# A change to a kernel

A Trainium2 kernel in raw Bass. Each change is traced through the code before it is run; then its result is given, and at the end why.

## The inputs

The reference program's inputs, by name, type and shape:

~~~text
L0_attn_x: float32 [2, 2048, 256]
L0_attn_Wq: float32 [256, 256]
L0_attn_bq: float32 [256]
L0_attn_Wk: float32 [256, 256]
L0_attn_bk: float32 [256]
L0_attn_Wv: float32 [256, 256]
L0_attn_bv: float32 [256]
L0_attn_Wo: float32 [256, 256]
L0_attn_bo: float32 [256]
L0_ffn_wqkv: float32 [2, 256, 1536]
L0_ffn_q_scale: float32 [2, 64]
L0_ffn_k_scale: float32 [2, 64]
L0_ffn_wo: float32 [2, 512, 256]
L0_ffn_ln_g: float32 [2, 256]
L0_ffn_ln_b: float32 [2, 256]
L0_ffn_w1: float32 [2, 256, 1364]
L0_ffn_b1: float32 [2, 1364]
L0_ffn_w2: float32 [2, 682, 256]
L0_ffn_b2: float32 [2, 256]
~~~

## The kernel

This version passes the check below. Parts that the changes do not touch are left out, as marked.

~~~python
from contextlib import ExitStack
import concourse.bass as bass
import numpy as np
from concourse import mybir
F32 = mybir.dt.float32
BF16 = mybir.dt.bfloat16
F32R = mybir.dt.float32r
ACT = mybir.ActivationFunctionType
ALU = mybir.AluOpType
AX = mybir.AxisListType
P = 128
B, T, C = 2, 2048, 256
NT = B * T // P
TB = T // P
H1, D1 = 16, 16
NH = B * H1
NC = C // P
# ... lines 18 to 23 left out
        nc.gpsimd.affine_select(out=ident[:], in_=ident[:], compare_op=ALU.not_equal, fill=1.0,
                                base=0, pattern=[[-1, P]], channel_multiplier=1).then_inc(made, 1)
# ... lines 26 to 30 left out
        self.t, self.skipped, self.turn = t, skipped, turn
        self.tiles = tiles
    def exists(self, d):
        return 0 <= self.t + self.skipped + d < self.tiles
    def layer(self, d):
        return (self.t + self.skipped + d) // NT
    def first(self, d):
        return self.turn is None and (self.t + self.skipped + d) % NT < 2
# ... lines 39 to 41 left out
    def tile(self, d):
        return (self.t + self.skipped + d) % 2 * TB + self.position(d)
    def slot(self, d, n=4):
        return (self.t + d) % n
# ... lines 46 to 58 left out
    def on(self, sem, per_step, when=lambda step: True):
        self.sems[sem.name] = (sem, per_step, when)
        self.fallen[sem.name] = 0
        return sem
    def upto(self, sem, count):
        self.eng.wait_ge(sem, count - self.fallen[sem.name])
    def fall(self, steps):
        for sem, per_step, when in self.sems.values():
# ... lines 67 to 71 left out
    t, skipped = segments[0][0], 0
    for first, steps, turns in segments:
# ... lines 74 to 85 left out
GROUP = 4
QKV_LEAD = 4
def project_phase(nc, ins, x_sb, V1, qk_dram, ident, identb):
    with ExitStack() as ctx:
        sb = lambda n, s, d=F32: ctx.enter_context(nc.sbuf_tensor(n, s, d))
        ps = lambda n, s, d=F32: ctx.enter_context(nc.psum_tensor(n, s, d))
        sem = nc.alloc_semaphore
# ... lines 93 to 100 left out
        stats = sb("stats0", [P, 4, 6])
        mv = sb("mv0", [P, 4, 2])
        rstd = sb("rstd0", [P, 4])
# ... lines 104 to 122 left out
        stats_made, mv_made, var_made, rstd_made, nmr_made = (sem(f"{n}0_made") for n in ("stats", "mv", "var", "rstd", "nmr"))
# ... lines 124 to 133 left out
        exists = lambda v: 0 <= v < NT
# ... lines 135 to 152 left out
        def _(dve):
            for t in steps:
# ... lines 155 to 188 left out
                if exists(t - 2):
                    v = t - 2
                    g, at = v // GROUP, v % GROUP
# ... lines 192 to 253 left out
        def _(act):
# ... lines 255 to 258 left out
            for t in steps:
# ... lines 260 to 272 left out
                if exists(t):
# ... lines 274 to 278 left out
                    nc.scalar.copy(V1[:, b * H1:(b + 1) * H1, t % TB, :], psV[:, s, 0:C].rearrange("p (h d) -> p h d", h=H1)).then_inc(v_copied, 1)
                if exists(t - 2):
                    v = t - 2
                    g, at = v // GROUP, v % GROUP
# ... lines 283 to 285 left out
                    nc.scalar.copy(hiT[:, g % 2, :, at * P:(at + 1) * P], psR[:, v % 2].rearrange("p (c t) -> p c t", c=4)).then_inc(qkT_rounded, 1)
SPLIT_ROWS = 3 * D1
SCORE_ROWS = SPLIT_ROWS + 2
SECOND = P // 2
BLOCKS = T // 512
# ... lines 291 to 294 left out
VW = 32
HALF = 256
LEAD = 5
AHEAD = BLOCKS * (TB + LEAD) - 1
# ... lines 299 to 312 stand in the diff
        nc.gpsimd.affine_select(out=mask_sb[:, keys], in_=mask_sb[:, keys], compare_op=ALU.is_ge, fill=NO_KEY,
# ... lines 314 to 320 stand in the diff
        sem = nc.alloc_semaphore
        q_stack = sb("q_stack", [P, BODY, T], F32R)
        k_stack = sb("k_stack", [P, BODY, T], F32R)
        v_ones = sb("v_ones", [P, BODY, TB, VW])
# ... lines 325 to 337 left out
        for_max_loaded, for_scores_loaded, rows_loaded = ([sem(f"{name}_loaded{slot}") for slot in range(BODY)] for name in ("for_max", "for_scores", "rows"))
# ... lines 339 to 419 left out
        def _(pool):
# ... lines 421 to 430 left out
            def split_max_and_v(r, slot, n):
                pool.wait_ge(maxima_taken, r + 1)
                chain(nc.gpsimd.tensor_copy(m_parts[:, 0:TB].bitcast(F32R), head_max[:, slot]))
                nc.gpsimd.tensor_tensor(out=m_parts[:, TB:2 * TB], in0=head_max[:, slot], in1=m_parts[:, 0:TB], op=ALU.subtract).then_inc(m_parts_made, 1)
                nc.gpsimd.tensor_copy(v_ones[:, slot, :, 0:D1], V1[:, n]).then_inc(v_made, 1)
            def head(r, n, left):
                if left > 1:
                    pool.wait_ge(raw_loaded, 16 * (r + 1))
                    nc.gpsimd.tensor_copy(raw_hi[:], raw[:]).then_inc(raw_rounded, 1)
                    pool.wait_ge(raw_rounded, r + 1)
                    nc.gpsimd.tensor_tensor(out=raw_lo[:], in0=raw[:], in1=raw_hi[:], op=ALU.subtract).then_inc(raw_split, 1)
                if left > 0:
# ... lines 443 to 449 stand in the diff
            def ring_unit():
                if len(ring["last"]) == UNITS:
                    pe.wait_ge(*ring["last"].pop(0))
                ring["item"] += 1
                return (ring["item"] - 1) % UNITS
# ... lines 455 to 457 left out
            def score_for_max(r, tile, block_of_keys, begun=None):
# ... lines 459 to 462 left out
                rows = slice(SECOND, SECOND + SPLIT_ROWS)
# ... lines 464 to 476 left out
            def score(r, s, j):
                item = BLOCKS * (TB * r + s) + j
# ... lines 479 to 510 left out
            def step(r, d, s, left, first=False):
# ... lines 512 to 541 left out
        def _(act):
# ... lines 543 to 546 left out
            def exponentiate(r, s, j):
                item = BLOCKS * (TB * r + s) + j
# ... lines 549 to 569 left out
        def _(dve):
# ... lines 571 to 582 left out
            def write_output(r, n, unit):
                next_item()
                item = aux[:, unit, 0].rearrange("p (c j d) -> p c j d", c=4, j=4)
# ... lines 586 to 608 left out
def output_phase(nc, ins, x_sb, QO, ident, x1_dram, load_weights):
    with ExitStack() as ctx:
        sb = lambda n, s, d=F32: ctx.enter_context(nc.sbuf_tensor(n, s, d))
        ps = lambda n, s, d=F32: ctx.enter_context(nc.psum_tensor(n, s, d))
        sem = nc.alloc_semaphore
# ... lines 614 to 617 left out
        oT = sb("oT2", [P, 4, C])
        y_normed = sb("y_normed", [P, 4, C])
        stats = sb("stats2", [P, 2, 4, 6])
        mv = sb("mv2", [P, 2, 4, 2])
        var_eps = sb("var_eps2", [P, 2, 4])
        minus_half = sb("minus_half2", [P, 1])
        rstd = sb("rstd2", [P, 2, 4])
# ... lines 625 to 630 left out
        stats_made, mv_made, var_made, rstd_made, nmr_made = ([sem(f"{x}2{j}_made") for j in range(2)] for x in ("stats", "mv", "var", "rstd", "nmr"))
# ... lines 632 to 677 left out
        def _(act):
            w = Waiter(act)
            w.on(oT_in_psum, 1), w.on(nmr_made[0], 1), w.on(nmr_made[1], 1)
            def normalise(dst, src, j, s, made):
                nc.scalar.activation(dst, src, ACT.Identity, bias=nmr[:, j, s:s + 1], scale=rstd[:, j, s:s + 1]).then_inc(made, 1)
            for st in walk(w, OUT_SEGMENTS, NT):
# ... lines 684 to 693 left out
                if st.exists(-5):
                    w.upto(nmr_made[1], st.t - 4)
                    normalise(x_sb[:, st.tile(-5), :], x1_sb[:, (st.t - 5) % 2, st.position(-5), :], 1, st.slot(-5), x1_normed)
# ... lines 697 to 728 left out
LAYERS = 2
FIRST, SECOND_OF_PAIR = 0, 1
H2, D2 = 8, 64
INNER = H2 * D2
HID = 682
HW = HID // P
HR = P // 2
HC = HW + 1
# ... lines 737 to 742 left out
PAIR = 2 * P
QKV = "kqv"
PLACES, LAYER_COLUMNS = {}, 0
for _name, _columns in (("k", NC * INNER), ("q", NC * INNER), ("v", NC * INNER), ("wo", INNER // P * C), ("w1", NC * W1_CHUNKS * P), ("w2", HC * C)):
    PLACES[_name] = (LAYER_COLUMNS, _columns)
# ... lines 748 to 764 stand in the diff
def here(step, d, of_pair):
    return step.exists(d) and of_pair in (None, step.tile_of_pair(0))
def hidden_stage(step):
    return -2 if step.tile_of_pair(0) == FIRST else 0
def last_layer(d):
    return lambda step: step.exists(d) and step.layer(d) == LAYERS - 1
def nth_last(step, d):
    before = sum((turns - 1) * steps for first, steps, turns in SEGMENTS if turns and first < NT)
    return step.t + before + d - (LAYERS - 1) * NT
def starts_layer(step, d):
    at = step.t + step.skipped + d
    return at // NT if step.turn is None and at in (0, NT) else None
def item_counts():
    ready, freed, n = {}, {}, {"ready": {"act": 0, "dve": 0}, "freed": {"act": 0, "dve": 0, "pool": 0}}
    t, skipped = SEGMENTS[0][0], 0
    for first, steps, turns in SEGMENTS:
        for _ in range(steps):
            step = Step(t, skipped, None, LAYERS * NT)
# ... lines 783 to 794 left out
class Weights:
    def __init__(self, nc, ctx):
        sb = lambda n, s, d=F32: ctx.enter_context(nc.sbuf_tensor(n, s, d))
        sem = nc.alloc_semaphore
# ... lines 799 to 814 left out
    def load_split(self, sp, split_dram, tiles, loaded, name, l):
        at, n = PLACES[name]
        shape = tiles[0].shape[1:]
        for part, tile in enumerate(tiles):
            source = split_dram[part, :, l * LAYER_COLUMNS + at:l * LAYER_COLUMNS + at + n]
            sp.dma_start(tile.bitcast(F32), source.rearrange("p (k n) -> p k n", k=shape[0])).then_inc(loaded, 16)
    def load_wqkv(self, sp, split_dram, i, l):
        self.load_split(sp, split_dram, [tile[:, i] for tile in self.wqkv], self.wqkv_loaded[i], QKV[i], l)
    def load_wo(self, sp, split_dram, l):
        self.load_split(sp, split_dram, [tile[:] for tile in self.wo], self.wo_loaded, "wo", l)
    def load_w1(self, sp, split_dram, l):
        self.load_split(sp, split_dram, [tile[:] for tile in self.w1], self.w1_loaded, "w1", l)
    def load_w2(self, sp, split_dram, l):
        self.load_split(sp, split_dram, [tile[:] for tile in self.w2], self.w2_loaded, "w2", l)
    def load(self, sp, ins, split_dram):
# ... lines 830 to 833 left out
        self.load_w2(sp, split_dram, 0)
        sp.dma_start(self.cos[:], ins["cos2"].rearrange("(t p) (a d) -> p t a d", p=P, a=2)).then_inc(self.loaded_dve, 16)
        sp.dma_start(self.sin[:], ins["sin2"].rearrange("(t p) (a d) -> p t a d", p=P, a=2)).then_inc(self.loaded_pool, 16)
        for name, tile, loaded in (("qk_scale", self.qk_scale, self.loaded_dve), ("b2", self.b2, self.loaded_pool)):
            sp.dma_start(tile[:], ins[name].partition_broadcast(P)).then_inc(loaded, 16)
# ... lines 839 to 845 stand in the diff
        (wqkv_hi, wqkv_lo), (wo_hi, wo_lo), (w1_hi, w1_lo), (w2_hi, w2_lo) = weights.wqkv, weights.wo, weights.w1, weights.w2
        qks_sb, cos_sb, sin_sb, b2_sb = weights.qk_scale, weights.cos, weights.sin, weights.b2
        lng_sb, lnb_sb, b1_sb, b1_dve = weights.ln_g, weights.ln_b, weights.b1, weights.b1_dve
        def buffers_in(space):
# ... lines 850 to 853 left out
                used[0] += n
                assert used[0] <= space.shape[1]
                names = "abcd"[:len(shape)]
                return view.rearrange(f"p ({' '.join(names)}) -> p {' '.join(names)}", **dict(zip(names, shape)))
# ... lines 858 to 863 stand in the diff
        carry_hi, carry_lo = sb("carry_hi", [P, 4, 1], F32R), sb("carry_lo", [P, 4, 1], F32R)
        squares = in_free(2, INNER)
        qk = in_free(2, INNER)
        qk_cos = in_free(2, INNER)
# ... lines 868 to 875 left out
        qT = sb("qT3", [P, 4, P])
        kT = sb("kT3", [P, 2, 2, 4, P])
# ... lines 878 to 882 left out
        PT = sb("PT3", [P, 4, 2, 2, P])
        oT_hi, oT_lo = sb("oT3_hi", [P, 4, P], F32R), sb("oT3_lo", [P, 4, P], F32R)
        x_mid = in_free(4, C)
        stats = sb("stats3", [P, 2, 6])
        mv = sb("mv3", [P, 2])
        var_eps = sb("var_eps3", [P, 1])
        rstd = sb("rstd3", [P, 1])
# ... lines 890 to 894 left out
        hn = sb("hn3", [P, 2, C])
        hT = sb("hT3", [P, NC, PAIR])
        hT_hi, hT_lo = sb("hT3_hi", [P, NC, PAIR], F32R), sb("hT3_lo", [P, NC, PAIR], F32R)
        act_hi, act_lo = sb("act3_hi", [P, HC, PAIR], F32R), sb("act3_lo", [P, HC, PAIR], F32R)
# ... lines 899 to 904 left out
        by_act, by_dve, by_pool = sem("read_by_act"), sem("read_by_dve"), sem("hidden_split_by_pool")
        ready_sem, freed_sem = {"act": for_act, "dve": for_dve}, {"act": by_act, "dve": by_dve, "pool": by_pool}
        loaded_act, loaded_dve, loaded_pool = weights.loaded_act, weights.loaded_dve, weights.loaded_pool
        wqkv_loaded, wo_loaded, w1_loaded, w2_loaded = weights.wqkv_loaded, weights.wo_loaded, weights.w1_loaded, weights.w2_loaded
# ... lines 909 to 914 stand in the diff
        cos_made, rot_made = sem("cos3_made"), sem("rot3_made")
        max_made, exps_made, rsums_made = sem("max3_made"), sem("exps3_made"), sem("rsums3_made")
        hstats_made, hmv_made, hrstd_made = sem("hstats_made"), sem("hmv_made"), sem("hrstd_made")
        gate_made, hidden_made, hidden_rounded = sem("gate_made"), sem("hidden_made"), sem("hidden_rounded")
        x_b2_made, norm2_floor, var_made = sem("x_b2_made"), sem("norm2_floor_made"), sem("var3_made")
        xT_rounded, oT_rounded, hT_rounded = sem("xT_rounded"), sem("oT_rounded"), sem("hT_rounded")
        fstats_made, fmv_made, fvar_made, frstd_made, fnmr_made = (sem(f"{x}_made") for x in ("fstats", "fmv", "fvar", "frstd", "fnmr"))
        last_x_written, x_normed, x_summed, out_stored = (sem(n) for n in ("last_x_written", "x_normed", "x_summed", "out_stored"))
# ... lines 923 to 925 left out
        of_second = lambda step: step.tile_of_pair(0) == SECOND_OF_PAIR
        def pieces_of(st):
            first = 3 if st.tile_of_pair(0) == FIRST else 0
            return [(p, slice(0, P if p < HW else HR)) for p in range(first, first + 3)]
# ... lines 930 to 947 stand in the diff
                        w.upto(x_summed, n - X1_SLOTS + 1)
                    sp.dma_start(x1_ring[:, slot], x1_dram[:, st.tile(-4)]).then_inc(x1_loaded[slot], 16)
                if last_layer(-5)(st):
                    w.upto(x_summed, nth_last(st, -5) + 1)
                    sp.dma_start(out_tiles[:, st.tile(-5)], x_sb[:, st.tile(-5)]).then_inc(out_stored, 16)
            sp.wait_ge(out_stored, 16 * NT)
        @block.gpsimd
        def _(pool):
            w = Waiter(pool)
            w.on(norm2_made, 2), w.on(hmv_made, 1)
            w.on(norm2_floor, 2), w.on(var_made, 1), w.on(qk_copied, 2)
            w.on(hidden_made, 3), w.on(hidden_rounded, 3)
            w.on(sin_table_made, 1, lambda step: step.exists(2) and step.tile_of_pair(2) == 0)
            w.on(fmv_made, 1, last_layer(-4)), w.on(fvar_made, 1, last_layer(-4)), w.on(x_normed, 1, last_layer(-5))
            for slot in range(X1_SLOTS):
# ... lines 963 to 968 stand in the diff
                by_half = lambda a: a.rearrange("p a (s d) -> p a s d", s=2)
                for table, source, scales, made in ((cos_table, cos_sb, qks_sb, cos_table_made), (sin_table, sin_sb, qks_swapped, sin_table_made)):
                    nc.gpsimd.tensor_tensor(out=by_half(table[:, place]), in0=source[:, position].unsqueeze(2).to_broadcast([P, 2, 2, D2 // 2]),
                                            in1=by_half(scales[:, layer]), op=ALU.mult).then_inc(made, 1)
            pool.wait_ge(scales_made, 2)
            for st in walk(w, SEGMENTS, LAYERS * NT):
                t = st.t
                if st.exists(0):
                    w.upto(hmv_made, t + 1)
                    nc.gpsimd.tensor_scalar(var_eps[:], mv[:, 1:2], EPS, None, ALU.add).then_inc(var_made, 1)
                    w.upto(var_made, t + 1)
                    nc.gpsimd.tensor_tensor(out=rstd[:], in0=var_eps[:], in1=minus_half[:, 0:1], op=ALU.pow).then_inc(hrstd_made, 1)
                    nc.gpsimd.tensor_tensor(out=x_sb[:, st.tile(0), :], in0=x_mid[:, st.slot(0)], in1=b2_sb[:, st.layer(0)], op=ALU.add).then_inc(x_b2_made, 1)
                if st.exists(3):
                    nc.gpsimd.tensor_copy(x_stage[:, st.slot(3, 2)], x_sb[:, st.tile(3), :]).then_inc(x_staged, 1)
# ... lines 984 to 998 left out
                if st.exists(hidden_stage(st)):
                    for j in range(3):
                        piece, rows = pieces_of(st)[j]
                        w.upto(hidden_made, 3 * (t - 1) + j + 1)
                        nc.gpsimd.tensor_copy(act_hi[rows, piece], act_full[rows, j]).then_inc(hidden_rounded, 1)
                        w.upto(hidden_rounded, 3 * (t - 1) + j + 1)
                        nc.gpsimd.tensor_tensor(out=act_lo[rows, piece], in0=act_full[rows, j], in1=act_hi[rows, piece], op=ALU.subtract).then_inc(by_pool, 1)
                if last_layer(-4)(st):
                    n = nth_last(st, -4)
                    w.upto(fmv_made, n + 1)
                    nc.gpsimd.tensor_scalar(fvar_eps[:], fmv[:, st.slot(-4), 1:2], EPS, None, ALU.add).then_inc(fvar_made, 1)
                    w.upto(fvar_made, n + 1)
                    nc.gpsimd.tensor_tensor(out=frstd[:, st.slot(-4)], in0=fvar_eps[:], in1=minus_half[:, 0:1], op=ALU.pow).then_inc(frstd_made, 1)
                if last_layer(-5)(st):
# ... lines 1013 to 1015 left out
                    nc.gpsimd.tensor_tensor(out=x_tile, in0=x_tile, in1=x1_ring[:, st.slot(-5, X1_SLOTS)], op=ALU.add).then_inc(x_summed, 1)
# ... lines 1017 to 1019 left out
        def _(pe):
            w = Waiter(pe)
            w.on(by_act, len(FREES["act"])), w.on(by_pool, 3)
# ... lines 1023 to 1033 stand in the diff
            def end(instruction, name):
                instruction.then_inc(ready_sem[READY_FOR[name]], 1)
            def project(st, name, out):
                i = QKV.index(name)
                for k in range(NC):
                    for n, (x_part, w_part) in enumerate(((xT_hi, wqkv_hi), (xT_hi, wqkv_lo), (xT_lo, wqkv_hi))):
                        last = nc.tensor.matmul(out[:], x_part[:, st.slot(2, 2), k * P:(k + 1) * P], w_part[:, i, k],
                                                start=(k == 0 and n == 0), stop=(k == NC - 1 and n == 2))
                end(last, name)
            def summands(pieces, begins):
# ... lines 1044 to 1052 stand in the diff
            for st in walk(w, SEGMENTS, LAYERS * NT):
                t = st.t
                if st.exists(1):
                    read("qT", t + 1)
                    read("kT", t + 1)
                    blocks = st.key_blocks(1)
                    n_keys = P * len(blocks)
                    for both in ((0, 1), (2, 3)):
                        outs = [begin(f"S{j}", t + 1) for j in both]
                        for u in range(2):
                            for j, out in zip(both, outs):
                                h = PAIRS[j][u]
                                rows = slice(h % 2 * D2, (h % 2 + 1) * D2)
                                at = 2 * u * P + blocks[0] * P
                                last = nc.tensor.matmul(out[:, at:at + n_keys].rearrange("p (b k) -> p b k", k=P), qT[rows, h // 2, :],
# ... lines 1068 to 1080 stand in the diff
                    for n, name in enumerate(("k", "q")):
                        if layer_begun is not None:
                            pe.wait_ge(wqkv_loaded[n], 32 * (layer_begun + 1))
                        project(st, name, begin(name, t + 2))
# ... lines 1085 to 1096 left out
                if st.exists(1):
                    for j in range(4):
                        read(f"normed{j // 2}", t + 1)
                        out = begin(f"PT{j}", t + 1)
                        for u in range(2):
                            for kb in st.key_blocks(1):
                                last = nc.tensor.transpose(out[:, (2 * u + kb) * P:(2 * u + kb + 1) * P], probs[:, j, u, kb * P:(kb + 1) * P], ident[:])
                        end(last, f"PT{j}")
                if st.exists(2):
                    if layer_begun is not None:
# ... lines 1107 to 1113 stand in the diff
                            last = nc.tensor.transpose(out[:, k * PAIR + i * P:k * PAIR + (i + 1) * P], hn[:, i, k * P:(k + 1) * P], ident[:])
                    end(last, "hT")
                if st.exists(1):
                    for j in range(4):
# ... lines 1118 to 1164 left out
        @block.scalar
        def _(act):
            w = Waiter(act)
            w.on(for_act, 1, lambda step: sum(r == "act" and here(step, d, of_pair) for _, d, r, _, of_pair in ITEMS)), w.on(max_made, 4)
# ... lines 1169 to 1174 stand in the diff
            for st in walk(w, SEGMENTS, LAYERS * NT):
                t = st.t
                if st.exists(1):
                    for j in range(4):
# ... lines 1179 to 1183 left out
                if st.exists(2):
                    for a, name in ((1, "k"), (0, "q")):
                        src = item(name, t + 2)
                        nc.scalar.copy(qk[:, a], src[:]).then_inc(qk_copied, 1)
                        nc.scalar.activation(squares[:, a], src[:], ACT.Square).then_inc(squares_made, 1)
                if st.exists(1):
                    blocks = slice(st.key_blocks(1)[0], st.key_blocks(1)[-1] + 1)
                    for j in range(4):
                        src = item(f"PT{j}", t + 1).rearrange("p (u b q) -> p u b q", u=2, b=2)
                        nc.scalar.copy(PT[:, j, :, blocks], src[:, :, blocks]).then_inc(by_act, 1)
                if st.exists(2):
                    src = item("v", t + 2)
# ... lines 1196 to 1206 stand in the diff
                if st.exists(hidden_stage(st)):
                    d, layer = hidden_stage(st), st.layer(hidden_stage(st))
                    for j, (piece, _) in enumerate(pieces_of(st)):
                        src = item(f"H{piece}", t + d)
# ... lines 1211 to 1215 left out
                if st.exists(2):
                    src = item("qT", t + 2)
                    nc.scalar.copy(qT[:].rearrange("p c t -> p (c t)"), src[:]).then_inc(by_act, 1)
                    src = item("kT", t + 2)
                    nc.scalar.copy(kT[:, st.slot(2) % 2, st.current(2)].rearrange("p c t -> p (c t)"), src[:]).then_inc(by_act, 1)
                if st.exists(3):
                    src = item("xT", t + 3)
# ... lines 1223 to 1226 left out
                    nc.scalar.copy(xT_hi[:, s, P + 1:], src[:, P:C - 1]).then_inc(xT_rounded, 1)
# ... lines 1228 to 1231 left out
        @block.vector
        def _(dve):
            w = Waiter(dve)
            w.on(for_dve, 1, lambda step: sum(r == "dve" and here(step, d, of_pair) for _, d, r, _, of_pair in ITEMS))
# ... lines 1236 to 1242 stand in the diff
            for l in range(LAYERS):
                nc.vector.tensor_scalar(qks_sb[:, l, 0], qks_sb[:, l, 0], -8.0, None, ALU.mult).then_inc(qscale_made, 1)
            dve.wait_ge(qscale_made, LAYERS)
            nc.vector.tensor_scalar(qks_swapped[:, :, :, 0:D2 // 2], qks_sb[:, :, :, D2 // 2:], -1.0, None, ALU.mult).then_inc(scales_made, 1)
            nc.vector.tensor_copy(qks_swapped[:, :, :, D2 // 2:], qks_sb[:, :, :, 0:D2 // 2]).then_inc(scales_made, 1)
            def item(name, v):
                if READY_FOR[name] == "dve":
                    w.upto(for_dve, ready[name, v])
                return bank(name)
            def mask_and_maximum(st, j):
                src = item(f"S{j}", st.t + 1)
                blocks = st.key_blocks(1)
                n_keys, mask_at = P * len(blocks), P if len(blocks) == 1 or st.current(1) == 0 else 0
                at = blocks[0] * P
# ... lines 1257 to 1261 left out
            def normalise(st, i):
                t = st.t
                both = slice(2 * i, 2 * i + 2)
                w.upto(exps_made, 4 * (t + 1) + 2 * i + 2)
                nc.vector.reciprocal(rsums[:, both], sums[:, both]).then_inc(rsums_made, 1)
                w.upto(rsums_made, 2 * (t + 1) + i + 1)
                blocks = st.key_blocks(1)
                p = probs[:, both, :, blocks[0] * P:(blocks[-1] + 1) * P]
                nc.vector.tensor_tensor(p, p, rsums[:, both].unsqueeze(3).to_broadcast([P, 2, 2, P * len(blocks)]), ALU.mult).then_inc(by_dve, 1)
            def times_cosines(st, n, a, name):
                w.upto(squares_made, 2 * (st.t + 2) + n + 1)
                nc.vector.tensor_tensor(qk_cos[:, a].rearrange("p (h d) -> p h d", d=D2), bank(name)[:].rearrange("p (h d) -> p h d", d=D2),
                                        cos_table[:, st.table(2), a].unsqueeze(1).to_broadcast([P, H2, D2]), ALU.mult).then_inc(by_dve, 1)
            def sum_of_squares(a):
                nc.vector.tensor_reduce(norm2[:, a], squares[:, a].rearrange("p (h d) -> p h d", d=D2), AX.X, ALU.add).then_inc(norm2_made, 1)
            x_pairs = x_sb[:].rearrange("p (b t) c -> p b t c", b=B)
            drained = 0
            for st in walk(w, SEGMENTS, LAYERS * NT):
                t = st.t
                at = None if st.turn is not None else t + st.skipped
                if st.exists(2):
                    w.upto(xT_rounded, t + 3)
                    src, s = bank("xT"), st.slot(2, 2)
                    nc.vector.tensor_copy(xT_lo[:, s, P:P + 1], zero_col[:] if st.first(2) else carry_lo[:, st.slot(0)])
                    nc.vector.tensor_tensor(xT_lo[:, s, 0:P], src[:, 0:P], xT_hi[:, s, 0:P], ALU.subtract)
                    nc.vector.tensor_tensor(carry_lo[:, st.slot(2)], src[:, C - 1:C], carry_hi[:, st.slot(2)], ALU.subtract)
                    nc.vector.tensor_tensor(xT_lo[:, s, P + 1:], src[:, P:C - 1], xT_hi[:, s, P + 1:], ALU.subtract).then_inc(by_dve, 1)
                if st.exists(1):
# ... lines 1290 to 1303 stand in the diff
                        w.upto(cos_table_made, st.pair(2) + 1)
                    times_cosines(st, 0, 1, "k")
                if st.exists(0):
# ... lines 1307 to 1313 stand in the diff
                        dve.drain().then_inc(wqkv_free[0], 1)
                    times_cosines(st, 1, 0, "q")
                    sum_of_squares(0)
# ... lines 1317 to 1324 stand in the diff
                    w.upto(sin_rnorm_made, 4 * (t + 2) + 2)
                    nc.vector.tensor_tensor(qk_rot[:, 0], qk_cos[:, 0], qk_sin[:, 0], ALU.add)
                    nc.vector.tensor_tensor(qk_cos[:, 1], qk_cos[:, 1], qk_sin[:, 1], ALU.add).then_inc(rot_made, 1)
                if last_layer(-4)(st):
# ... lines 1329 to 1332 left out
                    nc.vector.bn_stats(fstats[:, st.slot(-4)], x_sb[:, st.tile(-4), :]).then_inc(fstats_made, 1)
                if last_layer(-5)(st):
                    w.upto(frstd_made, nth_last(st, -5) + 1)
                    nc.vector.scalar_tensor_tensor(fnmr[:, st.slot(-5)], fmv[:, st.slot(-5), 0:1], -1.0, frstd[:, st.slot(-5)], ALU.mult, ALU.mult).then_inc(fnmr_made, 1)
# ... lines 1337 to 1339 left out
                if of_second(st) and st.exists(-3):
                    src = item("F", t - 3)
# ... lines 1342 to 1344 left out
                    if at == NT + 1:
                        dve.drain().then_inc(w2_free, 1)
                if st.exists(2):
                    w.upto(rot_made, t + 3)
                    w.upto(sin_rnorm_made, 4 * (t + 2) + 3)
                    nc.vector.tensor_tensor(qk_rot[:, 1].rearrange("p (h d) -> p h d", d=D2), qk_cos[:, 1].rearrange("p (h d) -> p h d", d=D2),
                                            rnorm[:, st.slot(2, 2), 1].unsqueeze(2).to_broadcast([P, H2, D2]), ALU.mult).then_inc(rotary_done, 1)
                if st.exists(1):
                    w.upto(oT_rounded, t + 2)
                    nc.vector.tensor_tensor(oT_lo[:].rearrange("p c t -> p (c t)"), bank("oT")[:], oT_hi[:].rearrange("p c t -> p (c t)"), ALU.subtract).then_inc(by_dve, 1)
                    if at == NT - 3:
                        dve.drain().then_inc(wqkv_free[2], 1)
                if st.exists(hidden_stage(st)):
                    layer = st.layer(hidden_stage(st))
                    for j, (piece, rows) in enumerate(pieces_of(st)):
                        w.upto(gate_made, 3 * (t - 1) + j + 1)
                        column = piece if piece < HW else 2 * HW
                        nc.vector.scalar_tensor_tensor(act_full[rows, j], bank(f"H{piece}")[rows, 0:PAIR], b1_dve[rows, layer, column:column + 1],
                                                       gate[rows, j], ALU.add, ALU.mult).then_inc(hidden_made, 1)
                    if at == NT:
# ... lines 1365 to 1371 stand in the diff
    with ExitStack() as ctx:
        hold = lambda c, n, s, d=F32: c.enter_context(nc.sbuf_tensor(n, s, d))
        x_sb = hold(ctx, "x_sb", [P, NT, C])
# ... lines 1375 to 1381 stand in the diff
        split_dram = nc.dram_tensor("split_dram", (2, P, PIECES * PIECE), F32).ap()
        with ExitStack() as till_fed:
            QO = hold(till_fed, "QO", [P, NH, TB, D1])
# ... lines 1385 to 1395 stand in the diff
    from concourse.bass_utils import run_bass_kernel_spmd
    i = {k.replace("L0_", ""): np.asarray(v) for k, v in inputs.items()}
    f32 = np.float32
    pos = np.arange(T, dtype=f32)
    inv = (f32(1.0) / f32(10000.0) ** (np.arange(0, D1, 2, dtype=f32) / f32(D1))).astype(f32)
    fr = pos[:, None] * inv[None, :]
    half = np.arange(0, D2, 2, dtype=f32)
    inv2 = (f32(1.0) / f32(10000.0) ** (half / f32(D2))).astype(f32)
    fr2 = pos[:, None] * inv2[None, :]
    base = (half + f32(0.4 * D2)) / f32(1.4 * D2)
# ... lines 1406 to 1441 left out
    ins = {k: nc.dram_tensor("in_" + k, v.shape, mybir.dt.from_np(v.dtype), kind="ExternalInput").ap()
# ... lines 1443 to 1447 left out
~~~

## The check

Each version is built for the chip and then run in the instruction-level simulator with its race detector on. The run must end, and the outputs must be finite and agree with the reference within bounds. A version can fail by a data race, a semaphore race, a deadlock, NaN or inf, wrong values, a read of memory that it has not written, or a refusal by the build. The simulator fills memory that was never written with NaN and refuses most reads of bytes that still belong to an earlier tile.

## Change 1, to the kernel above

~~~diff
--- before.py
+++ after.py
@@ -299,14 +299,8 @@
 LOADS = 6
 ROWS_STEP, OUT_STEP = TB - 3, 3
 PIECES, PIECE = NH - 2, 576
-def mask_and_shift(nc, pool, mask_sb, shift_sb):
-    mask_made, shift_made = nc.alloc_semaphore("mask_made"), nc.alloc_semaphore("shift_made")
-    nc.gpsimd.memset(shift_sb[:], 0.0).then_inc(shift_made, 1)
-    pool.wait_ge(shift_made, 1)
-    nc.gpsimd.affine_select(out=shift_sb[:, 0], in_=shift_sb[:, 0], compare_op=ALU.not_equal, fill=1.0,
-                            base=1, pattern=[[-1, P]], channel_multiplier=1)
-    nc.gpsimd.affine_select(out=shift_sb[:, 1], in_=shift_sb[:, 1], compare_op=ALU.not_equal, fill=1.0,
-                            base=-(P - 1), pattern=[[-1, P]], channel_multiplier=1)
+def local_mask(nc, pool, mask_sb):
+    mask_made = nc.alloc_semaphore("mask_made")
     nc.gpsimd.memset(mask_sb[:], 0.0).then_inc(mask_made, 1)
     pool.wait_ge(mask_made, 1)
     for keys in (slice(0, P), slice(2 * P, 3 * P)):
@@ -314,7 +308,7 @@
                                 base=0, pattern=[[1, P]], channel_multiplier=-1)
     nc.gpsimd.affine_select(out=mask_sb[:, P:2 * P], in_=mask_sb[:, P:2 * P], compare_op=ALU.is_ge, fill=NO_KEY,
                             base=0, pattern=[[-1, P]], channel_multiplier=1)
-def attention_phase(nc, raw_dram, split_dram, qk_dram, rows_dram, QO, V1, mask_sb, shift_sb, ident):
+def attention_phase(nc, raw_dram, split_dram, qk_dram, rows_dram, QO, V1, mask_sb, ident):
     with ExitStack() as ctx:
         sb = lambda n, s, d=F32: ctx.enter_context(nc.sbuf_tensor(n, s, d))
         ps = lambda n, s, d=F32: ctx.enter_context(nc.psum_tensor(n, s, d))
@@ -443,7 +437,7 @@
                     split_max_and_v(r + 1, (r + 1) % BODY, n + 1)
             split_max_and_v(0, 0, 0)
             all_heads(pool, head, ((maxima_taken, 1), (raw_loaded, 16), (raw_rounded, 1)))
-            mask_and_shift(nc, pool, mask_sb, shift_sb)
+            local_mask(nc, pool, mask_sb)
         @block.tensor
         def _(pe):
             ring = dict(item=0, dve=0, act=0, last=[])
@@ -748,17 +742,17 @@
     LAYER_COLUMNS += _columns
 X1_SLOTS = 2
 ITEMS = ([(f"S{j}", 1, "dve", 4 + j, None) for j in range(4)]
-         + [("shift", 0, "dve", 1, None), ("k", 2, "act", 2, None), ("q", 2, "act", 3, None), ("F", -3, "dve", 0, SECOND_OF_PAIR)]
+         + [("k", 2, "act", 2, None), ("q", 2, "act", 3, None), ("F", -3, "dve", 0, SECOND_OF_PAIR)]
          + [(f"PT{j}", 1, "act", 4 + j, None) for j in range(4)]
          + [("v", 2, "act", 2, None), ("hT", 0, "act", 1, SECOND_OF_PAIR), ("oT", 1, "act", 3, None)]
          + [(f"H{j}", 0, "act", 4 + j, SECOND_OF_PAIR) for j in range(3)]
          + [(f"H{3 + j}", -2, "act", 4 + j, FIRST) for j in range(3)]
-         + [("qT", 2, "act", 7, None), ("kT", 2, "act", 4, None), ("xT", 3, "act", 3, None), ("Y", 1, "dve", 1, None)])
+         + [("qT", 2, "act", 7, None), ("kT", 2, "act", 1, None), ("xT", 3, "act", 3, None), ("Y", 1, "dve", 2, None)])
 READY_FOR = {name: r for name, _, r, _, _ in ITEMS}
 BANK_OF = {name: b for name, _, _, b, _ in ITEMS}
 FREES = {"act": [(f"S{j}", 1, None) for j in range(4)] + [(f"PT{j}", 1, None) for j in range(4)] + [("v", 2, None), ("qT", 2, None), ("kT", 2, None)],
-         "dve": [("xT", 2, None), ("normed0", 1, None), ("normed1", 1, None), ("k", 2, None), ("shift", 0, None), ("q", 2, None),
-                 ("hT", 0, SECOND_OF_PAIR), ("F", -3, SECOND_OF_PAIR), ("oT", 1, None), ("Y", 1, None)],
+         "dve": [("xT", 2, None), ("normed0", 1, None), ("normed1", 1, None), ("k", 2, None), ("hn", 0, None), ("q", 2, None),
+                 ("hT", 0, SECOND_OF_PAIR), ("F", -3, SECOND_OF_PAIR), ("oT", 1, None)],
          "pool": [(f"H{j}", 0, SECOND_OF_PAIR) for j in range(3)] + [(f"H{3 + j}", -2, FIRST) for j in range(3)]}
 FREED_BY = {name: r for r, names in FREES.items() for name, _, _ in names}
 SEGMENTS = ((-3, 6, 0), (3, UNROLL, 6), (27, 10, 0), (37, UNROLL, 6), (61, 8, 0))
@@ -839,7 +833,7 @@
         for name, tile, loaded in (("ln_g", self.ln_g, self.loaded_act), ("ln_b", self.ln_b, self.loaded_act),
                                    ("b1", self.b1, self.loaded_act), ("b1", self.b1_dve, self.loaded_dve)):
             sp.dma_start(tile[:], ins[name]).then_inc(loaded, 16)
-def feed_forward_phase(nc, weights, split_dram, x_sb, free_space, x1_dram, out, mask_sb, shift_sb, ident):
+def feed_forward_phase(nc, weights, split_dram, x_sb, free_space, x1_dram, out, mask_sb, ident):
     with ExitStack() as ctx:
         sb = lambda n, s, d=F32: ctx.enter_context(nc.sbuf_tensor(n, s, d))
         sem = nc.alloc_semaphore
@@ -858,6 +852,8 @@
             return take
         in_free = buffers_in(free_space)
         zero_col = sb("zero_col", [P, 1])
+        zero_row = sb("zero_row", [1, P])
+        x_up = sb("x_up", [P, P])
         minus_half = sb("minus_half3", [P, H2])
         x_stage = in_free(2, C)
         xT_hi, xT_lo = sb("xT3_hi", [P, 2, 2 * P], F32R), sb("xT3_lo", [P, 2, 2 * P], F32R)
@@ -909,6 +905,7 @@
         wqkv_free = [sem(f"wqkv2_free{a}") for a in range(3)]
         wo_free, w1_free, w2_free = (sem(f"{n}_free") for n in ("wo2", "w1", "w2"))
         zero_made, half_made, qscale_made = (sem(f"{x}3_made") for x in ("zero", "half", "qscale"))
+        x_mid_made, up_arrived, rest_zeroed = sem("x_mid_made"), sem("up_arrived"), sem("rest_zeroed")
         x_staged, rotary_done = sem("x_staged"), sem("rotary_done")
         squares_made, norm2_made, sin_rnorm_made = sem("squares_made"), sem("norm2_made"), sem("sin_rnorm_made")
         qk_copied, scales_made, cos_table_made, sin_table_made = (sem(n) for n in ("qk3_copied", "scales_made", "cos_table_made", "sin_table_made"))
@@ -930,18 +927,32 @@
         block = ctx.enter_context(nc.Block())
         @block.sync
         def _(sp):
-            for i in range(3):
-                sp.wait_ge(wqkv_free[i], 1)
-                weights.load_wqkv(sp, split_dram, i, 1)
-            sp.wait_ge(wo_free, 1)
-            weights.load_wo(sp, split_dram, 1)
-            sp.wait_ge(w1_free, 1)
-            weights.load_w1(sp, split_dram, 1)
-            sp.wait_ge(w2_free, 1)
-            weights.load_w2(sp, split_dram, 1)
             w = Waiter(sp)
-            w.on(x_summed, 1, last_layer(-5))
+            w.on(x_summed, 1, last_layer(-5)), w.on(x_mid_made, 1, lambda step: step.exists(1))
+            sp.wait_ge(zero_made, 2)
             for st in walk(w, SEGMENTS, LAYERS * NT):
+                at = None if st.turn is not None else st.t + st.skipped
+                if at == NT - 3:
+                    for i in range(2):
+                        sp.wait_ge(wqkv_free[i], 1)
+                        weights.load_wqkv(sp, split_dram, i, 1)
+                if st.exists(1):
+                    w.upto(x_mid_made, st.t + 2)
+                    sp.dma_start(x_up[1:P], x_mid[0:P - 1, st.slot(1), P:C]).then_inc(up_arrived, 16)
+                    above = zero_row[:] if st.first(1) else x_mid[P - 1:P, st.slot(-1), P:C]
+                    sp.dma_start(x_up[0:1], above).then_inc(up_arrived, 16)
+                if at == NT - 3:
+                    sp.wait_ge(wqkv_free[2], 1)
+                    weights.load_wqkv(sp, split_dram, 2, 1)
+                if at == NT - 2:
+                    sp.wait_ge(wo_free, 1)
+                    weights.load_wo(sp, split_dram, 1)
+                if at == NT:
+                    sp.wait_ge(w1_free, 1)
+                    weights.load_w1(sp, split_dram, 1)
+                if at == NT + 1:
+                    sp.wait_ge(w2_free, 1)
+                    weights.load_w2(sp, split_dram, 1)
                 if last_layer(-4)(st):
                     n, slot = nth_last(st, -4), st.slot(-4, X1_SLOTS)
                     if n >= X1_SLOTS:
@@ -963,6 +974,7 @@
                 w.on(x1_loaded[slot], 16, lambda step, slot=slot: last_layer(-5)(step) and step.slot(-5, X1_SLOTS) == slot)
             nc.gpsimd.memset(minus_half[:], -0.5).then_inc(half_made, 1)
             nc.gpsimd.memset(zero_col[:], 0.0).then_inc(zero_made, 1)
+            nc.gpsimd.memset(zero_row[:], 0.0).then_inc(zero_made, 1)
             pool.wait_ge(half_made, 1)
             pool.wait_ge(loaded_pool, 16 * 2)
             def rotary_tables(place, layer, position):
@@ -1023,11 +1035,12 @@
             w.on(by_dve, 1, lambda step: sum(here(step, d, of_pair) for _, d, of_pair in FREES["dve"]))
             w.on(x_staged, 1), w.on(rotary_done, 1)
             last_in_bank = {}
+            pe.wait_ge(rest_zeroed, 2)
             def read(name, v):
                 w.upto(freed_sem[FREED_BY[name]], freed[name, v])
             def begin(name, v):
                 before = last_in_bank.get(BANK_OF[name])
-                if before:
+                if before and before[0] != "Y":
                     read(*before)
                 last_in_bank[BANK_OF[name]] = (name, v)
                 return bank(name)
@@ -1044,9 +1057,8 @@
                 out = bank("F")
                 for i in range(2):
                     for p in pieces:
-                        rows = slice(0, P if p < HW else HR)
                         for n, (a_part, w_part) in enumerate(((act_hi, w2_hi), (act_hi, w2_lo), (act_lo, w2_hi))):
-                            last = nc.tensor.matmul(out[:, i * C:(i + 1) * C], a_part[rows, p, i * P:(i + 1) * P], w_part[rows, p],
+                            last = nc.tensor.matmul(out[:, i * C:(i + 1) * C], a_part[:, p, i * P:(i + 1) * P], w_part[:, p],
                                                     start=(begins and i == 0 and p == pieces[0] and n == 0),
                                                     stop=(not begins and i == 1 and p == pieces[-1] and n == 2), skip_group_check=True)
                 return last
@@ -1068,13 +1080,6 @@
                                                         kT[rows, st.slot(1) % 2, blocks[0]:blocks[-1] + 1, h // 2, :], start=True, stop=True)
                                 if u == 1:
                                     end(last, f"S{j}")
-                if st.exists(0):
-                    read("Y", t)
-                    out = begin("shift", t)
-                    last = nc.tensor.matmul(out[:, 0:P], shift_sb[:, 0], x_mid[:, st.slot(0), P:C], start=True, stop=st.first(0))
-                    if not st.first(0):
-                        last = nc.tensor.matmul(out[:, 0:P], shift_sb[:, 1], x_mid[:, st.slot(-2), P:C], start=False, stop=True)
-                    end(last, "shift")
                 layer_begun = starts_layer(st, 2)
                 if st.exists(2):
                     read("xT", t + 2)
@@ -1107,7 +1112,7 @@
                         pe.wait_ge(wqkv_loaded[2], 32 * (layer_begun + 1))
                     project(st, "v", begin("v", t + 2))
                 if st.exists(0) and st.tile_of_pair(0) == SECOND_OF_PAIR:
-                    read("shift", t)
+                    read("hn", t)
                     out = begin("hT", t)
                     for k in range(NC):
                         for i in range(2):
@@ -1169,6 +1174,8 @@
             w.on(fnmr_made, 1, last_layer(-5))
             act.wait_ge(loaded_act, 48)
             act.wait_ge(zero_made, 1)
+            for part in (act_hi, act_lo):
+                nc.scalar.copy(part[HR:P, HW], zero_col[HR:P].to_broadcast([P - HR, PAIR])).then_inc(rest_zeroed, 1)
             def item(name, v):
                 w.upto(for_act, ready[name, v])
                 return bank(name)
@@ -1196,11 +1203,11 @@
                     nc.scalar.copy(v_sb[:, st.slot(2)], src[:]).then_inc(by_act, 1)
                 if st.exists(0) and of_second(st):
                     src = item("hT", t)
-                    for out in (hT, hT_hi):
-                        for k in range(NC):
+                    for k in range(NC):
+                        for out in (hT, hT_hi):
                             last = nc.scalar.activation(out[:, k], src[:, k * PAIR:(k + 1) * PAIR], ACT.Identity,
                                                         bias=lnb_sb[:, st.layer(0), k:k + 1], scale=lng_sb[:, st.layer(0), k:k + 1])
-                    last.then_inc(hT_rounded, 1)
+                        last.then_inc(hT_rounded, 1)
                 if st.exists(1):
                     src = item("oT", t + 1)
                     nc.scalar.copy(oT_hi[:].rearrange("p c t -> p (c t)"), src[:]).then_inc(oT_rounded, 1)
@@ -1236,7 +1243,7 @@
             for s_, n in ((squares_made, 2), (sin_rnorm_made, 4), (gate_made, 3), (hrstd_made, 1), (x_b2_made, 1), (hstats_made, 1),
                           (cos_made, 1), (rot_made, 1), (exps_made, 4), (rsums_made, 2), (xT_rounded, 1), (oT_rounded, 1)):
                 w.on(s_, n)
-            w.on(hT_rounded, 1, of_second)
+            w.on(hT_rounded, NC, of_second), w.on(up_arrived, 32, lambda step: step.exists(0))
             w.on(fstats_made, 1, last_layer(-4)), w.on(frstd_made, 1, last_layer(-5))
             w.on(cos_table_made, 1, lambda step: step.exists(2) and step.tile_of_pair(2) == 0)
             dve.wait_ge(loaded_dve, 48)
@@ -1290,14 +1297,16 @@
                     w.upto(sin_rnorm_made, 4 * (t + 1) + 4)
                     for j in range(4):
                         mask_and_maximum(st, j)
+                if st.exists(1):
+                    normalise(st, 0)
                 if st.exists(0):
-                    mid, up = x_mid[:, st.slot(0)], item("shift", t)
+                    mid = x_mid[:, st.slot(0)]
                     nc.vector.bn_stats(stats[:, 0], mid[:, 0:P])
-                    nc.vector.bn_stats(stats[:, 1], up[:, 0:P]).then_inc(hstats_made, 1)
+                    w.upto(up_arrived, 32 * (t + 1))
+                    nc.vector.bn_stats(stats[:, 1], x_up[:]).then_inc(hstats_made, 1)
                     w.upto(hstats_made, t + 1)
                     nc.vector.bn_aggr(mv[:], stats[:]).then_inc(hmv_made, 1)
                 if st.exists(1):
-                    normalise(st, 0)
                     normalise(st, 1)
                 if st.exists(2):
                     if st.tile_of_pair(2) == 0:
@@ -1307,7 +1316,7 @@
                     half = hn[:, st.tile_of_pair(0)]
                     w.upto(hrstd_made, t + 1)
                     nc.vector.tensor_scalar(half[:, 0:P], mid[:, 0:P], mv[:, 0:1], rstd[:], ALU.subtract, ALU.mult)
-                    nc.vector.tensor_scalar(half[:, P:C], up[:, 0:P], mv[:, 0:1], rstd[:], ALU.subtract, ALU.mult).then_inc(by_dve, 1)
+                    nc.vector.tensor_scalar(half[:, P:C], x_up[:], mv[:, 0:1], rstd[:], ALU.subtract, ALU.mult).then_inc(by_dve, 1)
                 if st.exists(2):
                     sum_of_squares(1)
                     if at == NT - 3:
@@ -1317,8 +1326,10 @@
                     if at == NT - 3:
                         dve.drain().then_inc(wqkv_free[1], 1)
                 if st.exists(0) and of_second(st):
-                    w.upto(hT_rounded, (t + 1) // 2)
-                    nc.vector.tensor_tensor(hT_lo[:], hT[:], hT_hi[:], ALU.subtract).then_inc(by_dve, 1)
+                    for k in range(NC):
+                        w.upto(hT_rounded, NC * ((t + 1) // 2 - 1) + k + 1)
+                        last = nc.vector.tensor_tensor(hT_lo[:, k], hT[:, k], hT_hi[:, k], ALU.subtract)
+                    last.then_inc(by_dve, 1)
                 if st.exists(2):
                     dve.drain().then_inc(cos_made, 1)
                     w.upto(cos_made, t + 3)
@@ -1365,7 +1376,7 @@
                         dve.drain().then_inc(w1_free, 1)
                 if st.exists(1):
                     src = item("Y", t + 1)
-                    nc.vector.tensor_tensor(x_mid[:, st.slot(1)], src[:, 0:C], x_sb[:, st.tile(1), :], ALU.add).then_inc(by_dve, 1)
+                    nc.vector.tensor_tensor(x_mid[:, st.slot(1)], src[:, 0:C], x_sb[:, st.tile(1), :], ALU.add).then_inc(x_mid_made, 1)
                     if at == NT - 2:
                         dve.drain().then_inc(wo_free, 1)
 def program(nc, ins, out):
@@ -1375,7 +1386,6 @@
         ident = hold(ctx, "ident", [P, P])
         identb = hold(ctx, "identb", [P, P], BF16)
         mask_sb = hold(ctx, "mask_sb", [P, 3 * P])
-        shift_sb = hold(ctx, "shift_sb", [P, 2, P])
         x1_dram = nc.dram_tensor("x1_dram", (P, NT, C), F32).ap()
         qk_dram = nc.dram_tensor("qk_dram", (2, 2, NH, D1, T), F32).ap()
         rows_dram = nc.dram_tensor("rows_dram", (NH, 2, T), F32).ap()
@@ -1385,11 +1395,11 @@
             with ExitStack() as heads:
                 V1 = hold(heads, "V1", [P, NH, TB, D1])
                 project_phase(nc, ins, x_sb, V1, qk_dram, ident, identb)
-                attention_phase(nc, ins["ff_weights"], split_dram, qk_dram, rows_dram, QO, V1, mask_sb, shift_sb, ident)
+                attention_phase(nc, ins["ff_weights"], split_dram, qk_dram, rows_dram, QO, V1, mask_sb, ident)
             weights = Weights(nc, till_fed)
             output_phase(nc, ins, x_sb, QO, ident, x1_dram, lambda sp: weights.load(sp, ins, split_dram))
             free_space = QO[:].rearrange("p n t d -> p (n t d)")
-            feed_forward_phase(nc, weights, split_dram, x_sb, free_space, x1_dram, out, mask_sb, shift_sb, ident)
+            feed_forward_phase(nc, weights, split_dram, x_sb, free_space, x1_dram, out, mask_sb, ident)
 def kernel(**inputs):
     import numpy as np
     import concourse.bacc as bacc
~~~

### Trace

**Step 1, the hunks in order.**
- `mask_and_shift` becomes `local_mask`. `shift_sb`, `shift_made` and two selects go, and signatures follow.
- ITEMS: `shift` goes. `kT` moves from bank 4 to 1, `Y` from 1 to 2.
- FREES["dve"]: `shift` becomes `hn`, and `Y` is dropped.
- New buffers are `zero_row` [1,128] and `x_up` [128,128]; new semaphores are `x_mid_made`, `up_arrived`, `rest_zeroed`.
- SP: weight reloads move into the walk, and two DMAs per tile fill `x_up`.
- Pool: `zero_row` memset, a second `zero_made`.
- PE: waits `rest_zeroed`, skips the read after `Y`, contracts all 128 rows in `summands`, loses the shift matmuls.
- ACT: zeroes rows 64 to 127 of piece 5; `hT_rounded` rises once per k.
- DVE: reads `x_up`, moves `normalise(st, 0)` up, splits `hT_lo` by k, and signals `x_mid_made`.

**Step 2, the shifted data.** Tile n alternates between batches, so its predecessor is n-2. At step t SP fills for tile t+1 from `x_mid[0:P - 1, st.slot(1), P:C]` and row 127 of `st.slot(-1)`, tile t-1. That matches the removed pair `slot(0)` and `slot(-2)` one step later. Shapes are [127,128] and [1,128]. For tiles 0, 1, 32 and 33 `first(1)` picks `zero_row`. Tiles 32 and 33 arise at steps 31 and 32, inside the straight segment 27 to 36, so `turn is None` holds. `zero_row` is ordered by `sp.wait_ge(zero_made, 2)`. Values agree.

**Step 3, is single-buffered `x_up` overwritten early?** At t=-1 SP waits `x_mid_made` for 1, then issues 32 worth of increments. DVE at t=0 waits `32 * (t + 1)` = 32, runs both readers, and ends the step with the add that makes `x_mid_made` 2. Only then does SP, at t=0, issue for tile 1. At t=5 the numbers are 192 and 7; the last fill is at tile index 62, read at 63. The Trainium skill's DMA page warns about two DMAs sharing a semaphore. Here the wait is for the full 32 of both, and no later pair can be in flight. Both readers precede the signalling add on DVE's strict FIFO.

**Step 4, may DVE overwrite `x_mid` under the DMA?** Slot (t-1)%4 is next written for tile t+3 at the end of DVE step t+2. DVE passed the wait for tile t+1's fill at step t+1. Closed by `w.upto(up_arrived, 32 * (t + 1))`.

**Step 5, loop counts.** The loops cover 24 tiles in six trips, hence four steps each. Both conditions are true throughout: `x_mid_made` falls by 4 and `up_arrived` by 128 per trip, equal to what is made. The body of `fall` is left out. `x1_loaded` also registers a DMA semaphore in this way, but how unseen lines order the decrement is not decided here.

**Step 6, bank 2 after `Y`.** PE order is k, v, Y, then the next step's k. `begin` skips the read when the predecessor is `Y`. Can k at step t+1 overwrite Y before DVE's add of step t reads it? Before k, PE executes `read("xT", t + 2)` of its own step. That increment comes from DVE's xT block at the start of step t+1, after the add on the same queue. When k no longer exists, at tile index 62, Y(63) follows Y(62). PE first needs `read(f"normed{j // 2}", t + 1)`, made in DVE step 62, after step 61's add. Both transitions are ordered.

**Step 7, bank 1 and bank 4.** kT(0) starts bank 1; hT(1) then reads the freed kT through ACT, and the next kT reads hT through DVE. DVE's `hT_lo` precedes `rotary_done`, so no cycle arises there. In bank 4, S0 now follows H0 or H3 and waits for `by_pool` of the previous step, as S1 and S2 do with H1/H4 and H2/H5. Pool's split needs only the previous step's hidden work.

**Step 8, the count order on DVE.** FREES lists xT, normed0, normed1, k, hn, q, hT, F, oT. The code increments in that order, also with `normalise(st, 0)` moved. `x_mid_made` no longer adds to `by_dve`, matching the dropped Y. Any other `read("Y")` would be in omitted lines; none is printed.

**Step 9, waits that left with `shift`.** `item("shift", t)` had ordered DVE's write of `hn` after PE's earlier transposes. What does so now? At step t=1 PE transposes `hn`, ACT reads the result and raises `hT_rounded`, and DVE waits for it in the same step. Writes at steps 2 and 3 come later on DVE. The writes to `probs` and `qk_rot` follow the S items, which PE issues after its older transposes. PE no longer reads `x_mid`.

**Step 10, `hT_rounded`.** At t=1 the thresholds are 1 and 2; at t=3 they are 3 and 4. For each k, ACT writes `hT` and then `hT_hi` before the increment. `w.on(hT_rounded, NC, of_second)` matches two per pair.

**Step 11, the full contraction.** HW is 5 and HR is 64. Pool writes only 64 rows of piece 5. Rows 64 to 127 of both parts are filled by ACT, 64 partitions by 256 columns, and PE waits for `rest_zeroed` 2. ACT waits `zero_made` 1, met first by the `zero_col` memset on Pool's FIFO. The matching w2 rows come in by `split_dram[part, :, ...]`, all partitions. Their packing is in lines left out, but finite values contribute zero. The scalar copy to SBUF F32R is legal by the engine's access rules.

**Step 12, SP as one queue.** At 29 it waits `wqkv_free[0]` and `[1]`, released in DVE step 29, which needs only tile 29's fill from step 28. `wqkv_free[2]` precedes the add of that step. `wo_free` comes at 30, and layer 1's wo is needed for Y(32) at 31. w1 is freed and loaded at 32 and first needed at 33. w2 is freed at 33, behind F(30), and by the F stage of -3 layer 1's first product falls after that step; the exact PE lines are left out. The `x_summed` waits at step t need only work of step t or earlier. No cycle appears.

**Step 13, space.** `shift_sb` took 1024 bytes per partition; `x_up` and `zero_row` take 512 + 512. In the feed-forward phase the growth is zero. Semaphores grow by two; the total is not formable.

**Step 14, weighing.** The riskiest new access is k's write over Y in bank 2 without its own read; `read("xT", t + 2)` closes it. Next is `x_up`, closed by `w.upto(x_mid_made, st.t + 2)`. Residual doubt lies in the unseen `fall` and PE lines. The forecast is a pass.

Verdict before the run: it passes the check (chance of passing: 86 in 100).

### Result

The version failed with a data race.

~~~text
RaceCondition: Single-core race (core 0)
READ(QO) without proper synchronization with prior op WRITE(QO) which is DVE instruction #4359, but this READ is only synchronized with DVE instructions through #4355.
Prior Instruction I-25407 : DVE TensorTensor wait:S[items_for_dve]>=86 out=[dt.float32@QO_set+7680:[[8192, 128], [1, 256]]] in=[dt.float32@bank2_set:[[512, 128], [1, 256]], dt.float32@x_sb_set+7936:[[8192, 128], [1, 256]]] op=AluOpType.add  update:S[x_mid_made]++1
Current Instruction I-25408 : DVE BNStats out=[dt.float32@stats3_set:[[12, 128], [1, 6]]] in=[dt.float32@QO_set+7680:[[8192, 128], [1, 128]]] 
~~~

## Trying a fix

DVE's add I-25407 (#4359) writes `x_mid`, inside QO, at 7680; DVE's BNStats I-25408 reads it there while ordered only through #4355. Columns 7936 are tile 31 of `x_sb`, hence n=31 or 63. The adjacent numbers fit n=63: at step 63 `st.exists(1)` is false, so no maxima and no `normalise(st, 0)`, whose `exps_made` wait otherwise likely orders the read, come between. Removing `item("shift", t)` set it off: PE had read `Y` first. Step 9 checked `hn` but not this read. The read needs a wait implying the add's completion. SP issues tile t+1's fills after `x_mid_made`, so `up_arrived`, moved above the first `bn_stats`, supplies it; a second waiter on `x_mid_made` would involve `fall` twice. Later `mid` readers follow it.

~~~diff
--- before.py
+++ after.py
@@ -1302,6 +1302,6 @@
                 if st.exists(0):
                     mid = x_mid[:, st.slot(0)]
+                    w.upto(up_arrived, 32 * (t + 1))
                     nc.vector.bn_stats(stats[:, 0], mid[:, 0:P])
-                    w.upto(up_arrived, 32 * (t + 1))
                     nc.vector.bn_stats(stats[:, 1], x_up[:]).then_inc(hstats_made, 1)
                     w.upto(hstats_made, t + 1)
~~~

At t=63 the wait is for 2048, reached only by the fills SP issued after `x_mid_made` told of tile 63's add, so both `bn_stats` calls follow that add. No count, semaphore or byte changes. SP's fill for step t belongs to its step t-1 and needs nothing later from DVE, so no deadlock is added. What remains is whether another fault, in `fall` or the tail steps, was hidden. A pass is likely. Chance of passing: 86 in 100.

The patched version passed the check.

The run confirms that moving the wait removes the race; the patched version was not run on a chip. The patch cures the fault, giving up overlap of the first `bn_stats` with the `x_up` fills. A DVE wait on `x_mid_made` would order the read too, but SP already counts that semaphore down, and whether a second waiter's counts come out right rests on `fall`, whose body is left out.

"At t=63 the wait is for 2048": 63 is `t + st.skipped`, and `skipped` is likely 40, so 32 × 24 = 768, less what fell. "hence n=31 or 63" and "involve `fall` twice" rest on left-out lines.

## Why change 1 failed

The deciding rule is on the Trainium skill's VectorE page: the pipeline flush between two VectorE instructions does not make a read after a write on that engine safe. In its measurements a semaphore, or one intervening VectorE instruction, removed the stale read. Here the two instructions are adjacent, with no wait between them that covers the add. In the passing kernel the add raised `by_dve`, PE did `read("Y", t)` before the shift matmul, and `item("shift", t)` made DVE wait for PE.

On a chip (not run) harm is unclear. The page measured stale data in the tail of the previous output, while this read takes columns 0 to 127 of 256.

The trace in hindsight. Step 9 went wrong. It asked what left with `item("shift", t)` but tested only PE's reads of `hn`, `probs`, `qk_rot` and `x_mid`, never DVE's own read of `x_mid`. Step 4 checked that buffer only for overwriting under the DMA. Step 8 noted that `x_mid_made` no longer adds to `by_dve` and did not ask who on DVE waits for the add.

Steps 3 and 6 looked at the last tiles, yet neither listed which guarded blocks DVE still runs for tile 63. Doing so, with the VectorE page's warning about a same-engine read after a write, would have settled it. The riskiest access named in step 14, k over Y in bank 2, was not the one that failed.

To carry over. When a cross-engine round trip is removed, look for reads on the producing engine that it also ordered. Trace them in every kind of step, including the last of a pipeline, where the guarded blocks whose waits covered them have dropped out.
